# A change to a kernel

A Trainium2 kernel in raw Bass. Each change is traced through the code before it is run; then its result is given, and at the end why.

## The inputs

From the reference program:

~~~python
kernel_name = 'mk_macaron_d1_jaxref_r8_3e8491'
~~~

The reference program's inputs, by name, type and shape:

~~~text
L0_attn_x: float32 [8, 256, 256]
L0_attn_wq_idx: float32 [256, 2048]
L0_attn_wk_idx: float32 [256, 128]
L0_attn_w_iw: float32 [256, 16]
L0_attn_wq: float32 [256, 2048]
L0_attn_wk: float32 [256, 128]
L0_attn_wv: float32 [256, 128]
L0_attn_wo: float32 [2048, 256]
L0_ffn_gate_w: float32 [256, 8]
L0_ffn_w_gate: float32 [8, 256, 176]
L0_ffn_w_up: float32 [8, 256, 176]
L0_ffn_w_down: float32 [8, 176, 256]
L0_ffn_sw_gate: float32 [256, 352]
L0_ffn_sw_up: float32 [256, 352]
L0_ffn_sw_down: float32 [352, 256]
~~~

## The kernel

This version passes the check below. Parts that the changes do not touch are left out, as marked.

~~~python
import numpy as np
import concourse.bass as bass
import concourse.mybir as mybir
from contextlib import ExitStack
T = 2048
D = 256
NG = 4
GT = 512
NH = 16
# ... lines 10 to 15 stand in the diff
SCALE = float(128) ** -0.5
EPS = 1e-5
def segments(c):
    out, at = [], 128 * c
    while at < 128 * (c + 1):
        e = at // HE
        end = min(128 * (c + 1), HE * (e + 1))
# ... lines 23 to 32 stand in the diff
    ctx = ExitStack()
    with ctx:
# ... lines 35 to 63 stand in the diff
            prog[eng].append((fn, list(waits), None, 0))
        def pe(sem, waits, mms):
            for n, (o, l, r, start, stop) in enumerate(mms):
                def fn(e, o=o, l=l, r=r, start=start, stop=stop):
                    return e.matmul(o, l, r, start=start, stop=stop, skip_group_check=True)
                w = waits if n == 0 else ()
                if n == len(mms) - 1:
                    return op("pe", fn, w, sem)
                quiet("pe", fn, w)
        def three(o, pairs, first=True, last=True):
            seq = [q for lh, ll, rh, rl in pairs for q in ((lh, rh), (lh, rl), (ll, rh))]
            return [(o, a, b, first and i == 0, last and i == len(seq) - 1) for i, (a, b) in enumerate(seq)]
        def f(ap):
            return ap.bitcast(f32)
        def copy(eng, o, i, waits, sem=None):
            if eng == "act":
                return op("act", lambda e: e.activation(o, i, ACT.Copy), waits, sem)
            return op(eng, lambda e: e.tensor_copy(o, i), waits, sem)
        def tt(eng, o, a, b, alu, waits, sem=None):
            return op(eng, lambda e: e.tensor_tensor(o, a, b, alu), waits, sem)
        def load(dst, src, waits, sem):
# ... lines 85 to 91 stand in the diff
        def weight(src, n, dst, waits=(), eh="act", el="dve"):
            s = nst[0] % 2
            nst[0] += 1
            t = load(stage[:, s, 0:n], src, stage_free[s], f"w{s}")
            hi, lo = dst[:, 0:n], dst[:, n:2 * n]
            a = copy(eh, hi, stage[:, s, 0:n], [t, *waits], "split_" + eh)
            b = tt(el, lo, stage[:, s, 0:n], f(hi), ALU.subtract, [a], "split_" + el)
            stage_free[s] = [b]
            return b
        def norm(g, ready, xn, xn_free, eng="dve"):
            for i in range(4):
                t = op("dve", lambda e, i=i: e.bn_stats(st[:, i, :], X[:, 4 * g + i, :]), ready if i == 0 else [])
            for i in range(4):
                t = op("dve", lambda e, i=i: e.bn_aggr(mv[:, i, :], st[:, i, :]), [t] if i == 0 else [])
            a, b, y, v = nt[:, :, 0], nt[:, :, 1], nt[:, :, 3], mv[:, :, 1]
            t = op("dve", lambda e: e.tensor_scalar(a, v, EPS, None, ALU.add), [t])
            t = op("dve", lambda e: e.tensor_scalar(b.bitcast(i32), a.bitcast(i32), 1, None,
                                                    ALU.logical_shift_right), [t])
            t = op("dve", lambda e: e.tensor_scalar(y.bitcast(i32), b.bitcast(i32), -1.0, float(0x5f3759df),
                                                    ALU.mult, ALU.add), [t])
            for _ in range(3):
                t = tt(eng, b, y, y, ALU.mult, [t])
                t = tt(eng, b, b, a, ALU.mult, [t])
                t = op(eng, lambda e: e.tensor_scalar(b, b, -0.5, 1.5, ALU.mult, ALU.add), [t])
                t = tt(eng, y, y, b, ALU.mult, [t])
            for i in range(4):
                t = op(eng, lambda e, i=i: e.tensor_scalar(xn[:, i, :], X[:, 4 * g + i, :], mv[:, i, 0:1],
                                                           nt[:, i, 3:4], ALU.subtract, ALU.mult),
# ... lines 120 to 131 stand in the diff
                    else:
# ... lines 133 to 143 stand in the diff
            GH = sb(f"GH{n}", [128, 3, GT], f32r, fs)
            GL = sb(f"GL{n}", [128, 3, GT], f32r, fs)
            CB = sb(f"CB{n}", [128, 4, GT], f32, fs)
            LG = sb(f"LG{n}", [128, 4, NE], f32, fs)
            EX = sb(f"EX{n}", [128, 4, NE], f32, fs)
            G1 = sb(f"G1{n}", [128, 4, NE * NE], f32, fs)
# ... lines 150 to 157 left out
            GB, UB, YB, RB = (0, 1), (2, 3), (4, 5), (6, 7)
            s_free, tm_free, cb_free = [[], []], [[], []], [[] for _ in range(4)]
            gh_free = [[], [], []]
            ncb = [0]
            XR = {}
            comb = {}
# ... lines 164 to 175 stand in the diff
                mms = [(PS[6][:, NE * i:NE * i + NE], xf[:, dc, 128 * i:128 * i + 128], gw[:, dc, :], dc == 0, dc == 1)
                       for i in range(4) for dc in range(2)]
                tg = pe("pe_gate", [ta, t_gw] + free[6], mms)
                XR[g] = (ta, th, tl, tp, [tg, tl])
                lg = PS[6][:, 0:32].rearrange("p (t e) -> p t e", e=NE)
# ... lines 181 to 201 left out
                t = op("dve", lambda e: e.reciprocal(sm[:], sm[:]), [t])
                t = tt("dve", EX[:], EX[:], bc(sm), ALU.mult, [t])
                t = op("dve", lambda e: e.scalar_tensor_tensor(EX[:], RK[:], 2.0, EX[:], ALU.is_lt, ALU.mult), [t])
                lg_free[0] = [t]
# ... lines 206 to 212 stand in the diff
                ct_free[0] = [comb[g]]
            def combine_rows(g, c):
                k = ncb[0] % 4
                ncb[0] += 1
                for i, (p, rows, e) in enumerate(segments(c)):
                    src = scratch[NG * n + g].rearrange("(t e) q -> e t q", e=NE)[e:e + 1, :, :]
# ... lines 219 to 226 stand in the diff
                fetch(i)
            prep_route(0)
            tasks = [(g, i) for g in range(NG) for i in range(NC)]
            cbs = {}
            routed = [(g, i) for g, i in tasks if ORDER[i] < 11]
            down_q = {}
            def down(g, i, tok, k3):
                c = ORDER[i]
                w = slots[c]
                for a in range(4):
                    y = PS[YB[a // 2]][:, 256 * (a % 2):256 * (a % 2) + 256]
                    sl = slice(128 * a, 128 * a + 128)
                    mms = [(y, GH[:, k3, sl], w[:, 512:768]), (y, GH[:, k3, sl], w[:, 1280:1536]),
                           (y, GL[:, k3, sl], w[:, 512:768])]
                    mms = [(*m, i == 0 and a % 2 == 0 and q == 0, i == NC - 1 and q == 2) for q, m in enumerate(mms)]
                    wts = [*tok] if a == 0 else []
                    if i == 0:
                        wts = wts + free[YB[a // 2]]
                    t = pe("pe_down", wts, mms)
                gh_free[k3] = [t]
                if i == NC - 1:
                    for b in range(2):
                        xs = X[:, 4 * g + 2 * b:4 * g + 2 * b + 2, :]
                        y = PS[YB[b]][:, :].rearrange("p (t d) -> p t d", d=D)
                        tx = op("dve", lambda e, xs=xs, y=y: e.scalar_tensor_tensor(xs, y, 0.5, xs, ALU.mult, ALU.add),
                                [t], "xres")
                        free[YB[b]] = [tx]
# ... lines 254 to 260 stand in the diff
                    if g == 0 and i + ahead < NC:
                        fetch(i + ahead)
                    if i == 0 and g > 0:
                        for r in range(4):
# ... lines 265 to 299 left out
                if g is not None and g + 1 < NG:
# ... lines 301 to 304 left out
                    elif i == 6:
                        prep_route(g + 1)
                    elif i == 10:
                        prep_comb(g + 1)
# ... lines 309 to 314 stand in the diff
        def fetch1(n):
            c = ORDER[n]
            wt1[c] = weight(wf_in[c], 768, slots1[c])
            if n in (2, 5, 8):
# ... lines 319 to 329 left out
        xres = [None] * NG
        xn = xf[:, :, :].rearrange("p c (t d) -> p (c t) d", d=D)
        XR, normed = {}, {}
        def into_attention(i, free, xn_free):
            if i == 3:
                normed[0] = norm(0, [xres[0]], xn, xn_free)
# ... lines 336 to 342 stand in the diff
        fs = ExitStack()
        A = lambda name, shape, dt=f32: sb(name, shape, dt, fs)
        PTH = R1[:, 16384:17152].rearrange("p (h n) -> p h n", h=2)
        PTL = R1[:, 17152:17920].rearrange("p (h n) -> p h n", h=2)
        OH, OL = R1[:, 17920:18432], R1[:, 18432:18944]
# ... lines 348 to 354 left out
        VH, VL = A("VH", [128, 4, 128], f32r), A("VL", [128, 4, 128], f32r)
# ... lines 356 to 365 left out
        R = A("R", [128, 2, 384])
        I = A("I", [128, 768])
        IW = A("IW", [128, 4, NH])
        QIF = A("QIF", [128, 2, 128])
        QB, SB_, TB, OB, YB = 0, (1, 2), (3, 4), 5, (6, 7)
        free = {k: list(v) for k, v in free1.items()}
        t_wq = [weight(wq_in[k], 512, R1[:, 1024 * k:1024 * k + 1024], edge, "pool", "pool") for k in range(8)]
        t_wo = [weight(wo_in[k], 512, R1[:, 8192 + 1024 * k:8192 + 1024 * k + 1024], edge, "pool", "pool") for k in range(8)]
        xn_free = [[]]
# ... lines 375 to 468 left out
        def head(g, h, wsrc, wtok, F, H, L, wf_, sem, bank=QB):
# ... lines 470 to 476 left out
            t = pe(sem, [th, tl, wtok[k]] + free[bank], three(PS[bank][:, :], pairs))
            p2 = PS[bank][:, :].rearrange("p (b z n) -> p b z n", b=2, z=2)
            t1 = copy("act", F, p2[:, :, 0, :], [t] + rf[wf_], sem + "f")
            t2 = copy("act", H, p2[:, :, 1, :], rf[wf_], sem + "h")
            t3 = tt("dve", L, p2[:, :, 1, :], f(H), ALU.subtract, [t2] + rf[wf_], sem + "l")
            free[bank] = [t3]
            if h == NH - 1 and sem == "pe_q":
                xbuf_free[b] = [t]
            return [t1, t2, t3]
        def products(bank, b, F, H, L, KXF, KXH, KXL, waits, sem):
# ... lines 487 to 490 left out
            return pe(sem, waits + free[bank], mms)
# ... lines 492 to 524 left out
        SMT, PTT, OT, YT = {}, {}, {}, {}
# ... lines 526 to 561 left out
        def normalise(U):
# ... lines 563 to 573 left out
            SMT[U] = list(ts.values())
        def flip_p(U):
            k = U % 2
            for i in range(2):
# ... lines 578 to 584 stand in the diff
                    else:
                        quiet("pe", fn, w)
                th = copy("act", PTH[:, i, :], o[:, 0:384], [t] + rf["pt"], "pth")
                tl = tt("dve", PTL[:, i, :], o[:, 0:384], f(PTH[:, i, :]), ALU.subtract, [th] + rf["pt"], "ptl")
# ... lines 589 to 610 left out
        def wo(U):
# ... lines 612 to 630 left out
            rf["o"] = [t]
            if j == 7:
                xs = X[:, 4 * g + 2 * b:4 * g + 2 * b + 2, :]
                y = PS[bank][:, :].rearrange("p (t d) -> p t d", d=D)
# ... lines 635 to 646 stand in the diff
        idx_project(0, 0)
        for h in range(NH):
            if h + 1 < NH:
                idx_project(0, h + 1)
# ... lines 651 to 676 left out
        for U in range(64):
# ... lines 678 to 741 left out
            if u == 13:
                if g + 1 < NG:
                    pend = topk(g + 1)
                if g + 2 < NG:
                    flip_group(g + 2)
# ... lines 747 to 760 stand in the diff
            if U < 66:
                pv(U - 2)
            if U < 65:
                flip_p(U - 1)
        fs.close()
# ... lines 766 to 775 stand in the diff
        def run(e, name):
            seen = {}
            for fn, waits, sem, inc in prog[name]:
                for s, v in waits:
# ... lines 780 to 783 left out
                if sem is not None:
                    ins.then_inc(sems[sem], inc)
# ... lines 786 to 802 left out
def kernel(**inputs):
# ... lines 804 to 810 left out
    def chunked(w, s):
        w = _np.concatenate([w.transpose(1, 0, 2).reshape(D, NE * HE), s, _np.zeros((D, 32), w.dtype)], axis=1)
        return halves(w).reshape(128, 2, NC, 128).transpose(2, 0, 1, 3).reshape(NC, 128, 256)
    down = _np.concatenate([a["ffn_w_down"].reshape(NE * HE, D), a["ffn_sw_down"],
                            _np.zeros((32, D), a["ffn_w_down"].dtype)], axis=0).reshape(NC, 128, D)
    wf = _np.concatenate([chunked(a["ffn_w_gate"], a["ffn_sw_gate"]), chunked(a["ffn_w_up"], a["ffn_sw_up"]), down],
# ... lines 817 to 829 stand in the diff
        "wq_in": by_pairs(a["attn_wq"]),
        "wo_in": a["attn_wo"].reshape(8, 2, 128, D).transpose(0, 2, 1, 3).reshape(8, 128, 512),
    }
    nc = _bacc.Bacc("TRN2", target_bir_lowering=False, num_devices=1)
    args = []
    for name in arrays:
        arrays[name] = _np.ascontiguousarray(arrays[name])
        args.append(nc.dram_tensor(name, arrays[name].shape, _mybir.dt.from_np(arrays[name].dtype),
                                   kind="ExternalInput").ap())
    args.append(nc.dram_tensor("out_0", (T, D), _mybir.dt.float32, kind="ExternalOutput").ap())
# ... lines 840 to 842 left out
~~~

## The check

Each version is built for the chip and then run in the instruction-level simulator with its race detector on. The run must end, and the outputs must be finite and agree with the reference within bounds. A version can fail by a data race, a semaphore race, a deadlock, NaN or inf, wrong values, a read of memory that it has not written, or a refusal by the build. The simulator fills memory that was never written with NaN and refuses most reads of bytes that still belong to an earlier tile.

## Change 1, to the kernel above

~~~diff
--- before.py
+++ after.py
@@ -10,6 +10,9 @@
 NE = 8
 HE = 176
 NC = 14
+NT = 23
+BLOCK = 2432
+PLACES = [21504 + 4608, 21504 + 7040, 0, 2432, 4864, 8192, 10624, 13056]
 ORDER = [11, 12, 13, 0, 1, 2, 3, 4, 5, 6, 7, 8, 9, 10]
 NEG = -1e30
 MARK = -3e38
@@ -23,10 +26,11 @@
         out.append((at - 128 * c, end - at, e))
         at = end
     return out
-def macaron_kernel(nc, x, ident_in, less_in, gw_in, wf_in, wqi_in, ws_in, wiw_in, wq_in, wo_in, out):
+def macaron_kernel(nc, x, cst_in, row_in, tok_in, less_in, gw_in, wf_in, wex_in, wqi_in, ws_in, wiw_in, wq_in, wo_in, out):
     f32 = mybir.dt.float32
     f32r = mybir.dt.float32r
     i32 = mybir.dt.int32
+    u32 = mybir.dt.uint32
     ALU = mybir.AluOpType
     ACT = mybir.ActivationFunctionType
     AX = mybir.AxisListType
@@ -35,29 +39,49 @@
         def sb(name, shape, dt=f32, stack=ctx):
             return stack.enter_context(nc.sbuf_tensor(name, shape, dt))
         X = sb("X", [128, 16, D])
-        R1 = sb("R1", [128, 21504], f32r)
-        R2 = sb("R2", [128, 9728], f32r)
+        RR = sb("RR", [128, 31232], f32r)
+        R1, R2 = RR[:, 0:21504], RR[:, 21504:31232]
         stage = sb("stage", [128, 2, 768])
         xf = sb("xf", [128, 2, GT])
         xh = sb("xh", [128, 2, 2, GT], f32r)
         xl = sb("xl", [128, 2, 2, GT], f32r)
-        ident = sb("ident", [128, 128])
+        cst = sb("cst", [128, 256])
+        ident, upper = cst[:, 0:128], cst[:, 128:256]
+        ones = sb("ones", [128, 128])
+        IDX = sb("IDX", [128, 2, 2, 8], u32)
+        OFF = sb("OFF", [1, 2, 24], i32)
+        IDT = sb("IDT", [128, 2, NT], u32)
+        TID = sb("TID", [128, 16])
+        zero = sb("zero", [NT, 128])
         gw = sb("gw", [128, 2, NE])
         wiw = sb("wiw", [128, 2, NH])
         st = sb("st", [128, 4, 6])
         mv = sb("mv", [128, 4, 2])
         nt = sb("nt", [128, 4, 4])
         PS = [ctx.enter_context(nc.psum_tensor(f"ps{i}", [128, 512], f32)) for i in range(8)]
+        def dram(name, shape, dt=f32):
+            return nc.dram_tensor(name, shape, dt, kind="Internal").ap()
+        xnd = dram("xnd", [T, D])
+        tabs = [dram(f"tab{h}", [128 * NT, 1]) for h in range(2)]
+        ysd = [dram(f"ysd{h}", [128 * NT, D]) for h in range(2)]
         scratch = nc.dram_tensor("comb_scratch", [2 * NG, 32, 128], f32, kind="Internal").ap()
         prog = {e: [] for e in ("pe", "act", "dve", "pool", "sp")}
         count = {}
         last_of = {}
-        def op(eng, fn, waits=(), sem=None):
-            inc = 16 if eng == "sp" else 1
+        def carve(arena, at, shape):
+            v = arena[:, at:at + int(np.prod(shape))]
+            if len(shape) == 2:
+                v = v.rearrange("p (a b) -> p a b", b=shape[1])
+            elif len(shape) == 3:
+                v = v.rearrange("p (a b c) -> p a b c", b=shape[1], c=shape[2])
+            return v
+        def op(eng, fn, waits=(), sem=None, dma=False):
+            inc = 16 if eng == "sp" or dma else 1
             if sem is None:
                 sem = eng
             count[sem] = count.get(sem, 0) + inc
-            last_of[eng] = (sem, count[sem])
+            if not dma:
+                last_of[eng] = (sem, count[sem])
             prog[eng].append((fn, list(waits), sem, inc))
             return (sem, count[sem])
         def quiet(eng, fn, waits=()):
@@ -85,7 +109,7 @@
             return op("sp", lambda e: e.dma_start(dst, src), waits, sem)
         XT = [None] * NG
         XT[0] = load(X[:, 0:4, :], x[0:512, :].rearrange("(t p) d -> p t d", p=128), [], "x0")
-        t_id = load(ident[:], ident_in, [], "c0")
+        t_id = load(cst[:], cst_in, [], "c0")
         t_gw = load(gw[:], gw_in.rearrange("p (c e) -> p c e", c=2), [], "c1")
         stage_free = [[], []]
         nst = [0]
@@ -120,12 +144,12 @@
                        [t] + xn_free if i == 0 else [], "xn_" + eng)
             return t
         xbuf_free = [[], []]
-        def flip(g, xn, t_xn, banks, bank_free):
+        def flip(g, xn, t_xn, banks, bank_free, xf_free=()):
             pts = []
             for dc in range(2):
                 for i in range(4):
                     o, s = PS[banks[dc]][:, 128 * i:128 * i + 128], xn[:, i, 128 * dc:128 * dc + 128]
-                    fn = lambda e, o=o, s=s: e.transpose(o, s, ident[:])
+                    fn = lambda e, o=o, s=s: e.transpose(o, s, ident)
                     w = ([t_xn, t_id] if dc == 0 else []) + bank_free[dc] if i == 0 else []
                     if i == 3:
                         pts.append(op("pe", fn, w, "pe_xt"))
@@ -133,11 +157,11 @@
                         quiet("pe", fn, w)
             b = g % 2
             for dc in range(2):
-                ta = copy("act", xf[:, dc, :], PS[banks[dc]][:, :], [pts[1]], "xf")
+                ta = copy("act", xf[:, dc, :], PS[banks[dc]][:, :], [pts[1], *xf_free], "xf")
             th = copy("dve", xh[:, b, :, :], xf[:, :, :], [ta] + xbuf_free[b], "xh")
             tl = tt("dve", xl[:, b, :, :], xf[:, :, :], f(xh[:, b, :, :]), ALU.subtract, [th], "xl")
             return ta, th, tl, pts[1]
-        def ffn(n, res_ready, slots, wt, on_group, tail_loads, fetch, ahead, bank_free, ready0=None, hook=None):
+        def ffn(n, res_ready, slots, wt, on_group, tail_loads, fetch, ahead, bank_free, hook=None):
             xn = xf[:, :, :].rearrange("p c (t d) -> p (c t) d", d=D)
             S = sb(f"S{n}", [128, 2, GT], f32, fs)
             TM = sb(f"TM{n}", [128, 2, GT], f32, fs)
@@ -164,12 +188,9 @@
             lg_free, ct_free = [[]], [[]]
             nt_, rt = {}, {}
             def prep_norm(g):
-                nt_[g] = norm(g, res_ready(g), xn, XR[g - 1][4] if g else [], "pool" if n else "dve")
+                nt_[g] = norm(g, res_ready(g), xn, XR[g - 1][4] if g else [], "dve")
             def prep_flip(g):
-                if g == 0 and ready0:
-                    XR[g] = ready0
-                else:
-                    XR[g] = flip(g, xn, nt_[g], RB, [free[6], free[7]])
+                XR[g] = flip(g, xn, nt_[g], RB, [free[6], free[7]])
                 free[6] = free[7] = free[7] + [XR[g][0]]
             def prep_route(g):
                 ta, th, tl, tp = XR[g]
@@ -206,7 +227,7 @@
                 rt[g] = t
             def prep_comb(g):
                 t = pe("pe_gate", [rt[g], t_id] + free[7],
-                       [(PS[7][0:32, 0:128], EX[:, :, :].rearrange("p t e -> p (t e)"), ident[:], True, True)])
+                       [(PS[7][0:32, 0:128], EX[:, :, :].rearrange("p t e -> p (t e)"), ident, True, True)])
                 t = copy("act", CT[:], PS[7][0:32, 0:128], [t] + ct_free[0])
                 free[7] = [t]
                 comb[g] = load(scratch[NG * n + g], CT[:], [t], f"cs{g % 2}")
@@ -219,8 +240,7 @@
                     t = load(CB[p:p + rows, k, :].rearrange("p (t q) -> p t q", q=128),
                              src.to_broadcast([rows, 4, 128]), [comb[g]] + cb_free[k], f"cb{k}")
                 return k, t
-            if not ready0:
-                prep_norm(0)
+            prep_norm(0)
             fetch(0)
             prep_flip(0)
             for i in range(1, ahead):
@@ -254,7 +274,7 @@
                     on_group(g, tx)
                 return t
             last = None
-            for s, (g, i) in enumerate(tasks + [None, None]) if False else enumerate(tasks + [(None, None)] * 2):
+            for s, (g, i) in enumerate(tasks + [(None, None)] * 2):
                 if g is not None:
                     c = ORDER[i]
                     w = slots[c]
@@ -309,6 +329,348 @@
                 if g == NG - 1 and hook:
                     hook(i, free, XR[g][4])
             return free, [last]
+        def gather(dst, src, idx, waits, sem):
+            return op("pool", lambda e: e.indirect_dma_start(
+                out=dst, out_offset=None, in_=src, in_offset=bass.IndirectOffsetOnAxis(ap=idx, axis=0)),
+                waits, sem, dma=True)
+        t_ones = op("pool", lambda e: e.memset(ones[:], 1.0), [])
+        t_zero = op("pool", lambda e: e.memset(zero[:], 0.0), [])
+        t_tid = load(TID[:], tok_in, [], "c4")
+        zeroed = [load(tabs[h].rearrange("(a p) o -> a (p o)", p=128), zero[:], [t_zero], f"z{h}") for h in range(2)]
+        class Moe:
+            def __init__(self, FA, RA, base, ready, on_group, bank_free, edge, eng):
+                self.ready, self.on_group, self.eng = ready, on_group, eng
+                self.free = {k: list(bank_free.get(k, [])) for k in range(8)}
+                self.edge = edge
+                F = lambda at, *shape: carve(FA, at, shape)
+                self.SM_ = F(0, 2, GT)
+                self.TM = F(1024, 2, GT)
+                self.XS = F(0, 4, D)
+                self.S = F(1024, 2, 176)
+                self.G = F(1376, 2, 176)
+                self.YS = F(2048, 2, D)
+                self.GA = F(2560, 2, 2, D)
+                self.XN = F(base, 4, D)
+                b = base + 1024
+                v = {}
+                for name, shape in (("LG", (8, NE)), ("EX", (8, NE)), ("SEL", (8, NE)), ("C", (8, NE)), ("MS", (8, NE)),
+                                    ("CS", (9, NE)), ("RK", (8, NE)), ("NTI", (NE,)), ("NTF", (NE,)), ("BE", (NE,)),
+                                    ("IB", (NE,)), ("mx", (8,)), ("sm", (8,)), ("SH", (8,)), ("SS", (8,)),
+                                    ("G1", (4, 64)), ("G2", (4, 64)), ("ROW", (248,)), ("W2", (32,)),
+                                    ("SL", (2, 128))):
+                    v[name] = F(b, *shape)
+                    b += int(np.prod(shape))
+                assert b <= FA.shape[1], b
+                self.LG, self.EX, self.SEL, self.C, self.MS = v["LG"], v["EX"], v["SEL"], v["C"], v["MS"]
+                self.CS, self.RK, self.NTI, self.NTF, self.BE = v["CS"], v["RK"], v["NTI"], v["NTF"], v["BE"]
+                self.IB, self.mx, self.sm, self.SH, self.SS = v["IB"], v["mx"], v["sm"], v["SH"], v["SS"]
+                self.G1, self.G2, self.ROW, self.W2, self.SL = v["G1"], v["G2"], v["ROW"], v["W2"], v["SL"]
+                self.GH = carve(RA, 0, (3, GT))
+                self.GL = carve(RA, 1536, (3, GT))
+                self.XTH = carve(RA, 0, (3, D))
+                self.XTL = carve(RA, 768, (3, D))
+                self.GTH = carve(RA, 1536, (2, D))
+                self.GTL = carve(RA, 2048, (2, D))
+                self.t_row = load(self.ROW, row_in, edge, "row")
+                self.XR, self.nt = {}, {}
+                self.xn_free, self.xf_free = list(edge), []
+                self.lg = {}
+                self.stored = []
+                self.sm_free = [list(edge), list(edge)]
+                self.tm_free = [list(edge), list(edge)]
+                self.gh_free = [list(edge) for _ in range(3)]
+                self.xs_free = [list(edge) for _ in range(4)]
+                self.xt_free = [list(edge) for _ in range(3)]
+                self.s_free = [list(edge), list(edge)]
+                self.gt_free = [list(edge), list(edge)]
+                self.ys_free = [list(edge), list(edge)]
+                self.ga_free = [list(edge), list(edge)]
+                self.off, self.idt, self.idx, self.w2, self.tab = {}, {}, {}, {}, {}
+                self.ysd = {}
+                self.left = {g: 5 for g in range(NG)}
+                self.experts = []
+                self.wrote = {}
+            def norm(self, g):
+                self.nt[g] = norm(g, self.ready(g) + self.edge, self.XN, self.xn_free, self.eng)
+                t = load(xnd[512 * g:512 * g + 512, :].rearrange("(t p) d -> p t d", p=128), self.XN,
+                         [self.nt[g]], f"xnd{g % 2}")
+                self.stored.append(t)
+                self.xn_free = [t]
+            def flip(self, g):
+                free = self.free
+                self.XR[g] = flip(g, self.XN, self.nt[g], (6, 7), [free[6], free[7]], self.xf_free)
+                free[6] = free[7] = [self.XR[g][0]]
+                self.xn_free = self.xn_free + [self.XR[g][3]]
+            def logits(self, g):
+                free, o = self.free, 4 * (g % 2)
+                ta, th, tl, tp = self.XR[g]
+                mms = [(PS[6][:, NE * i:NE * i + NE], xf[:, dc, 128 * i:128 * i + 128], gw[:, dc, :], dc == 0, dc == 1)
+                       for i in range(4) for dc in range(2)]
+                tg = pe("pe_gate", [ta, t_gw] + free[6], mms)
+                self.xf_free = [tg, tl]
+                LG, G1, G2 = self.LG[:, o:o + 4, :], self.G1, self.G2
+                t = copy("dve", LG, PS[6][:, 0:32].rearrange("p (t e) -> p t e", e=NE), [tg] + self.lg.get("free", []))
+                free[6] = [t]
+                four = [128, 4, NE, NE]
+                j_ = LG.rearrange("p t (o e) -> p t o e", o=1).to_broadcast(four)
+                e_ = LG.rearrange("p t (e o) -> p t e o", o=1).to_broadcast(four)
+                v = lambda a: a.rearrange("p t (e j) -> p t e j", j=NE)
+                t1 = tt("dve", v(G1), j_, e_, ALU.is_gt, [t])
+                t2 = tt("dve", v(G2), j_, e_, ALU.is_ge, [])
+                less = self.ROW[:, 184:248]
+                lb = less.rearrange("p (o n) -> p o n", o=1).to_broadcast([128, 4, 64])
+                t2 = tt("dve", G2, G2, lb, ALU.mult, [t2, self.t_row])
+                t2 = tt("dve", G1, G1, G2, ALU.max, [t2])
+                RK = self.RK[:, o:o + 4, :]
+                t2 = op("dve", lambda e: e.tensor_reduce(RK, v(G1), AX.X, ALU.add), [t2])
+                self.lg[g] = t2
+            def choose(self, h):
+                LG, EX, SEL, C, RK, mx, sm, CS = (self.LG, self.EX, self.SEL, self.C, self.RK, self.mx, self.sm, self.CS)
+                bc = lambda a: a.rearrange("p (t o) -> p t o", o=1).to_broadcast([128, 8, NE])
+                t = op("dve", lambda e: e.tensor_scalar(SEL, RK, 2.0, None, ALU.is_lt), [self.lg[2 * h + 1]])
+                tc = op("dve", lambda e: e.memset(CS[:, 0, :], 0.0), [])
+                ts = op("dve", lambda e: e.tensor_reduce(mx, LG, AX.X, ALU.max), [])
+                ts = tt("dve", EX, LG, bc(mx), ALU.subtract, [ts])
+                te = op("act", lambda e: e.activation(EX, EX, ACT.Exp), [ts])
+                for i in range(8):
+                    tc = tt("dve", CS[:, i + 1, :], CS[:, i, :], SEL[:, i, :], ALU.add, [tc, t])
+                tp = pe("pe_gate", [tc, t_id, t_ones] + self.free[6],
+                        [(PS[6][:, 0:72], ones[:], CS.rearrange("p t e -> p (t e)"), True, False),
+                         (PS[6][:, 0:64], upper, SEL.rearrange("p t e -> p (t e)"), False, True)])
+                t = op("dve", lambda e: e.tensor_reduce(sm, EX, AX.X, ALU.add), [te])
+                t = op("dve", lambda e: e.reciprocal(sm, sm), [t])
+                t = tt("dve", EX, EX, bc(sm), ALU.mult, [t])
+                t = op("dve", lambda e: e.scalar_tensor_tensor(C, EX, 0.5, SEL, ALU.mult, ALU.mult), [t])
+                self.placed = (tp, t)
+            def place(self, h):
+                SEL, C, MS, LG, NTI, NTF, BE, IB, SH, SS, ROW = (
+                    self.SEL, self.C, self.MS, self.LG, self.NTI, self.NTF, self.BE, self.IB, self.SH, self.SS, self.ROW)
+                tp, tw = self.placed
+                bc = lambda a: a.rearrange("p (t o) -> p t o", o=1).to_broadcast([128, 8, NE])
+                ts = lambda o, i, a, b, o1, o2, w: op("dve", lambda e: e.tensor_scalar(o, i, a, b, o1, o2), w)
+                nti = NTI.bitcast(i32)
+                t = ts(nti, PS[6][:, 64:72], 127.0, None, ALU.add, ALU.bypass, [tp])
+                t = ts(nti, nti, 7, None, ALU.logical_shift_right, ALU.bypass, [t])
+                t = copy("dve", NTF, nti, [t])
+                m = self.G1[:, 0, :].rearrange("p (e j) -> p e j", j=NE)
+                less = ROW[:, 184:248].rearrange("p (e j) -> p e j", j=NE)
+                t = tt("dve", m, less, NTF.rearrange("p (o j) -> p o j", o=1).to_broadcast([128, NE, NE]), ALU.mult, [t])
+                t = op("dve", lambda e: e.tensor_reduce(BE, m, AX.X, ALU.add), [t])
+                ti = tt("dve", IB, BE, NTF, ALU.add, [t])
+                t = ts(BE, BE, 128.0, 1.0, ALU.mult, ALU.add, [ti])
+                pos = PS[6][:, 0:64].rearrange("p (t e) -> p t e", e=NE)
+                t = tt("dve", MS, pos, BE.rearrange("p (o e) -> p o e", o=1).to_broadcast([128, 8, NE]), ALU.add, [t])
+                self.free[6] = [t]
+                t = tt("dve", MS, MS, SEL, ALU.mult, [t])
+                t1 = op("dve", lambda e: e.tensor_reduce(SH, MS, AX.X, ALU.max), [t])
+                t2 = op("dve", lambda e: e.tensor_reduce(SS, MS, AX.X, ALU.add), [])
+                idx = IDX[:, h, :, :]
+                t1 = ts(idx[:, 0, :], SH, -1.0, None, ALU.add, ALU.bypass, [t1])
+                t2 = op("dve", lambda e: e.scalar_tensor_tensor(idx[:, 1, :], SS, -1.0, SH, ALU.add, ALU.subtract), [t2])
+                self.idx[h] = t2
+                w2 = self.W2.rearrange("p (h k t) -> p h k t", h=2, k=2)
+                t = tt("dve", LG, MS, bc(SH), ALU.is_equal, [tw])
+                t = tt("dve", LG, LG, C, ALU.mult, [t])
+                t3 = op("dve", lambda e: e.tensor_reduce(w2[:, h, 0, :], LG, AX.X, ALU.add), [t])
+                t = tt("dve", C, C, LG, ALU.subtract, [t])
+                t = op("dve", lambda e: e.tensor_reduce(w2[:, h, 1, :], C, AX.X, ALU.add), [t])
+                self.w2[h] = t
+                cm = self.G2[0:1, :, :].rearrange("p a b -> p (a b)")[:, 0:7 * NT].rearrange("p (j e) -> p j e", e=7)
+                jv = ROW[0:1, 0:161].rearrange("p (j e) -> p j e", e=7)
+                ibv = IB[0:1, 0:7].rearrange("p (o e) -> p o e", o=1).to_broadcast([1, NT, 7])
+                st_ = ROW[0:1, 161:168].rearrange("p (o e) -> p o e", o=1).to_broadcast([1, NT, 7])
+                t = tt("dve", cm, ibv, jv, ALU.is_le, [t, self.t_row])
+                t = tt("dve", cm, cm, st_, ALU.mult, [t])
+                offf = self.EX[0:1, :, :].rearrange("p a b -> p (a b)")[:, 0:NT]
+                t = op("dve", lambda e: e.tensor_reduce(offf, cm, AX.X, ALU.add), [t])
+                self.off[h] = ts(OFF[0:1, h, 0:NT], offf, float(PLACES[0]), None, ALU.add, ALU.bypass, [t])
+                self.lg["free"] = [self.off[h]]
+                for i in range(8):
+                    for k in range(2):
+                        t = op("pool", lambda e, i=i, k=k: e.indirect_dma_start(
+                            out=tabs[h], out_offset=bass.IndirectOffsetOnAxis(ap=IDX[:, h, k, i:i + 1], axis=0),
+                            in_=TID[:, 8 * h + i:8 * h + i + 1], in_offset=None),
+                            [t1, self.idx[h], t_tid, zeroed[h]] if i + k == 0 else [], f"tab{h}", dma=True)
+                self.tab[h] = load(self.SL[0:NT, h, :], tabs[h].rearrange("(a p) o -> a (p o)", p=128), [t], f"slot{h}")
+            def turn_ids(self, h):
+                t = pe("pe_gate", [self.tab[h], t_id] + self.free[6],
+                       [(PS[6][:, 0:NT], self.SL[0:NT, h, :], ident[0:NT, 0:NT], True, True)])
+                t = copy("dve", IDT[:, h, :], PS[6][:, 0:NT], [t])
+                self.free[6] = self.idt[h] = [t]
+            def shared(self, groups, slots, wt, between):
+                free = self.free
+                tasks = [(g, i) for g in groups for i in range(3)]
+                queue = {}
+                for s, (g, i) in enumerate(tasks + [(None, None)] * 2):
+                    if g is not None:
+                        w = slots[i]
+                        ta, th, tl, tp = self.XR[g]
+                        b = g % 2
+                        toks = []
+                        for z in range(2):
+                            bk = 2 * z + s % 2
+                            pairs = [(w[:, z * 256 + dc * 128:z * 256 + dc * 128 + 128],
+                                      w[:, 768 + z * 256 + dc * 128:768 + z * 256 + dc * 128 + 128],
+                                      xh[:, b, dc, :], xl[:, b, dc, :]) for dc in range(2)]
+                            toks.append(pe("pe_gu", [th, tl, wt[i]] + free[bk], three(PS[bk][:, :], pairs)))
+                        if i == 2:
+                            xbuf_free[b] = [toks[1]]
+                        k2, k3 = s % 2, s % 3
+                        S, TM, GH, GL = self.SM_[:, k2, :], self.TM[:, k2, :], self.GH[:, k3, :], self.GL[:, k3, :]
+                        t = op("act", lambda e, S=S, gb=s % 2: e.activation(S, PS[gb][:, :], ACT.Silu),
+                               [toks[0]] + self.sm_free[k2], "silu")
+                        free[s % 2] = [t]
+                        t = tt("dve", TM, S, PS[2 + s % 2][:, :], ALU.mult, [t, toks[1]] + self.tm_free[k2])
+                        free[2 + s % 2] = [t]
+                        self.sm_free[k2] = [t]
+                        t1 = copy("act", GH, TM, [t] + self.gh_free[k3], "gh")
+                        t2 = tt("dve", GL, TM, f(GH), ALU.subtract, [t1, *self.gh_free[k3]], "gl")
+                        self.tm_free[k2] = [t2]
+                        queue[s] = (g, i, [t1, t2], k3)
+                    if s - 2 in queue:
+                        self.shared_down(slots, *queue.pop(s - 2))
+                    if between:
+                        between.pop(0)()
+                for lst in (self.xs_free, self.s_free, self.xt_free, self.gt_free):
+                    for q in lst:
+                        q += [last_of["dve"], last_of["pe"]]
+            def shared_down(self, slots, g, i, toks, k3):
+                w, free = slots[i], self.free
+                for a in range(4):
+                    bk = 4 + a // 2
+                    y = PS[bk][:, 256 * (a % 2):256 * (a % 2) + 256]
+                    sl = slice(128 * a, 128 * a + 128)
+                    mms = [(y, self.GH[:, k3, sl], w[:, 512:768]), (y, self.GH[:, k3, sl], w[:, 1280:1536]),
+                           (y, self.GL[:, k3, sl], w[:, 512:768])]
+                    mms = [(*m, i == 0 and a % 2 == 0 and q == 0, i == 2 and q == 2) for q, m in enumerate(mms)]
+                    wts = (toks if a == 0 else []) + (free[bk] if i == 0 else [])
+                    t = pe("pe_down", wts, mms)
+                self.gh_free[k3] = [t]
+                if i == 2:
+                    for b in range(2):
+                        xs = X[:, 4 * g + 2 * b:4 * g + 2 * b + 2, :]
+                        y = PS[4 + b][:, :].rearrange("p (t d) -> p t d", d=D)
+                        tx = op("dve", lambda e, xs=xs, y=y: e.scalar_tensor_tensor(xs, y, 0.5, xs, ALU.mult, ALU.add),
+                                [t] + [self.wrote[q] for q in (4 * g + 2 * b, 4 * g + 2 * b + 1) if q in self.wrote],
+                                "xres")
+                        free[4 + b] = [tx]
+                        self.wrote[4 * g + 2 * b] = self.wrote[4 * g + 2 * b + 1] = tx
+                    self.done(g, tx)
+            def done(self, g, t):
+                self.left[g] -= 1
+                if self.left[g] == 0:
+                    self.on_group(g, t)
+            def fetch_x(self, h, j):
+                k = j % 4
+                return gather(self.XS[:, k, :], xnd, IDT[:, h, j:j + 1],
+                              [*self.idt[h], *self.stored] + self.xs_free[k], f"xs{k}")
+            def sparse(self, h, between):
+                free = self.free
+                regs, xt, gt = {}, {}, {}
+                xs = {j: self.fetch_x(h, j) for j in range(3)}
+                def turn_x(j):
+                    k = j % 3
+                    for dc in range(2):
+                        fn = lambda e, dc=dc: e.transpose(PS[0][:, 128 * dc:128 * dc + 128],
+                                                          self.XS[:, j % 4, 128 * dc:128 * dc + 128], ident)
+                        if dc == 0:
+                            quiet("pe", fn, [xs[j], t_id] + free[0])
+                        else:
+                            t = op("pe", fn, [], "pe_t")
+                    self.xs_free[j % 4] = [t]
+                    th = copy("act", self.XTH[:, k, :], PS[0][:, 0:256], [t] + self.xt_free[k], "xth")
+                    tl = tt("dve", self.XTL[:, k, :], PS[0][:, 0:256], f(self.XTH[:, k, :]), ALU.subtract,
+                            [th] + self.xt_free[k], "xtl")
+                    free[0] = [tl]
+                    xt[j] = [th, tl]
+                def hidden(j):
+                    k, bk, ks = j % 3, 1 + j % 2, j % 2
+                    def take(e):
+                        regs[j] = e.value_load(OFF[0:1, h, j:j + 1], min_val=0, max_val=max(PLACES))
+                    prog["pe"].append((take, [self.off[h]], None, 0))
+                    seq = []
+                    for dc in range(2):
+                        H, L = (a[:, k, 128 * dc:128 * dc + 128] for a in (self.XTH, self.XTL))
+                        seq += [(H, 352 * dc), (H, 704 + 352 * dc), (L, 352 * dc)]
+                    for q, (l, o) in enumerate(seq):
+                        fn = lambda e, l=l, o=o, q=q: e.matmul(PS[bk][:, 0:352], l, RR[:, bass.ds(regs[j] + o, 352)],
+                                                               start=q == 0, stop=q == 5, skip_group_check=True)
+                        if q == 5:
+                            t = op("pe", fn, [], "pe_h")
+                        else:
+                            quiet("pe", fn, xt[j] + self.experts + free[bk] if q == 0 else [])
+                    self.xt_free[k] = [t]
+                    ts = op("act", lambda e: e.activation(self.S[:, ks, :], PS[bk][:, 0:176], ACT.Silu),
+                            [t] + self.s_free[ks], "silu")
+                    tm = tt("dve", self.G[:, ks, :], self.S[:, ks, :], PS[bk][:, 176:352], ALU.mult,
+                            [ts] + self.s_free[ks])
+                    free[bk] = [tm]
+                    gt[j] = [tm]
+                def turn_g(j):
+                    ks = j % 2
+                    for z in range(2):
+                        fn = lambda e, z=z: e.transpose(PS[3][0:88, 128 * z:128 * z + 128],
+                                                        self.G[:, ks, 88 * z:88 * z + 88], ident)
+                        if z == 0:
+                            quiet("pe", fn, gt[j] + free[3])
+                        else:
+                            t = op("pe", fn, [], "pe_t")
+                    self.s_free[ks] = [t]
+                    th = copy("act", self.GTH[0:88, ks, :], PS[3][0:88, 0:256], [t] + self.gt_free[ks], "gth")
+                    tl = tt("dve", self.GTL[0:88, ks, :], PS[3][0:88, 0:256], f(self.GTH[0:88, ks, :]), ALU.subtract,
+                            [th] + self.gt_free[ks], "gtl")
+                    free[3] = [tl]
+                    gt[j] = [th, tl]
+                def down(j):
+                    ks, bk = j % 2, 4 + j % 2
+                    seq = []
+                    for z in range(2):
+                        H, L = (a[0:88, ks, 128 * z:128 * z + 128] for a in (self.GTH, self.GTL))
+                        seq += [(H, 1408 + 256 * z), (H, 1920 + 256 * z), (L, 1408 + 256 * z)]
+                    for q, (l, o) in enumerate(seq):
+                        fn = lambda e, l=l, o=o, q=q: e.matmul(PS[bk][:, 0:256], l, RR[0:88, bass.ds(regs[j] + o, 256)],
+                                                               start=q == 0, stop=q == 5, skip_group_check=True)
+                        if q == 5:
+                            t = op("pe", fn, [], "pe_d")
+                        else:
+                            quiet("pe", fn, gt[j] + free[bk] if q == 0 else [])
+                    self.gt_free[ks] = [t]
+                    t = copy("dve" if j % 2 else "act", self.YS[:, ks, :], PS[bk][:, 0:256], [t] + self.ys_free[ks],
+                             "ys" + "ab"[j % 2])
+                    free[bk] = [t]
+                    t = load(ysd[h][128 * j:128 * j + 128, :], self.YS[:, ks, :], [t], f"yst{ks}")
+                    self.ys_free[ks] = [t]
+                    self.ysd[h, ks] = t
+                turn_x(0)
+                turn_x(1)
+                for j in range(NT + 2):
+                    if j + 3 < NT:
+                        xs[j + 3] = self.fetch_x(h, j + 3)
+                    if j < NT:
+                        hidden(j)
+                    if 0 <= j - 1 < NT:
+                        turn_g(j - 1)
+                    if j >= 2:
+                        down(j - 2)
+                    if j + 2 < NT:
+                        turn_x(j + 2)
+                    if between:
+                        between.pop(0)()
+                for lst in (self.sm_free, self.tm_free, self.gh_free):
+                    for q in lst:
+                        q += [last_of["dve"], last_of["pe"]]
+            def collect(self, h, i):
+                k, tile = i % 2, 8 * h + i
+                w2 = self.W2.rearrange("p (h k t) -> p h k t", h=2, k=2)
+                for r in range(2):
+                    t = gather(self.GA[:, k, r, :], ysd[h], IDX[:, h, r, i:i + 1],
+                               [self.ysd[h, 0], self.ysd[h, 1], self.idx[h]] + self.ga_free[k], f"ga{k}{r}")
+                    tx = op("dve", lambda e, r=r: e.scalar_tensor_tensor(
+                        X[:, tile, :], self.GA[:, k, r, :], w2[:, h, r, i:i + 1], X[:, tile, :], ALU.mult, ALU.add),
+                        [t, self.w2[h]] + ([self.wrote[tile]] if tile in self.wrote else []), "xres")
+                    self.wrote[tile] = tx
+                self.ga_free[k] = [tx]
+                self.done(tile // 4, tx)
         fs = ExitStack()
         slots1 = {c: R1[:, 1536 * c:1536 * c + 1536] for c in range(NC)}
         wt1 = {}
@@ -336,7 +698,7 @@
             if i == 7:
                 XR[0] = flip(0, xn, normed[0], (6, 7), [free[6], free[7]])
                 free[6] = free[7] = [XR[0][0]]
-        free1, last1 = ffn(0, lambda g: [XT[g]], slots1, wt1, after_group1, [], fetch1, 3, {}, None, into_attention)
+        free1, last1 = ffn(0, lambda g: [XT[g]], slots1, wt1, after_group1, [], fetch1, 3, {}, into_attention)
         t_iw, t_small, t_wqi = late["iw"], late["small"], late["wqi"]
         fs.close()
         edge = [last_of[e] for e in ("pe", "act", "dve")]
@@ -578,7 +940,7 @@
                 o = PS[TB[i]]
                 srcs = [SP[:, k, i, 0:128], SP[:, k, i, 128:256], SP[:, k, i, 256:384]]
                 for z, s_ in enumerate(srcs):
-                    fn = lambda e, o=o, z=z, s_=s_: e.transpose(o[:, 128 * z:128 * z + 128], s_, ident[:])
+                    fn = lambda e, o=o, z=z, s_=s_: e.transpose(o[:, 128 * z:128 * z + 128], s_, ident)
                     w = SMT[U] + free[TB[i]] if z == 0 else []
                     if z == 2:
                         t = op("pe", fn, w, "pe_t")
@@ -635,12 +997,14 @@
                 tx = tt("dve", xs, xs, y, ALU.add, [t], "xres")
                 free[bank] = [tx]
                 xres[g] = tx
-        slots2, wt2 = {}, {}
-        for n, c in enumerate(ORDER):
-            slots2[c] = R2[:, 1536 * n:1536 * n + 1536] if n < 6 else R1[:, 1536 * (n - 6):1536 * (n - 6) + 1536]
-        def fetch2(n):
-            if n >= 6:
-                wt2[ORDER[n]] = weight(wf_in[ORDER[n]], 768, slots2[ORDER[n]], q_edge if n < 11 else edge2)
+        slots2 = [R2[:, 1536 * i:1536 * i + 1536] for i in range(3)]
+        wt2, experts2 = [], []
+        def shared2(i, waits):
+            wt2.append(weight(wf_in[11 + i], 768, slots2[i], waits, "pool", "pool"))
+        def expert2(e, part, waits, eh="pool", el="pool"):
+            at = PLACES[e]
+            n, o = (704, 0) if part == 0 else (512, 704)
+            experts2.append(weight(wex_in[e][:, o:o + n], n, RR[:, at + 2 * o:at + 2 * o + 2 * n], waits, eh, el))
         project(0, 0)
         weights_of_heads(0)
         do_norm(1)
@@ -747,14 +1111,18 @@
                 if g == NG - 2:
                     r2_edge = [(s, count[s]) for s in ("pe_qi", "pe_k", "pe_v")]
             if g == NG - 1:
-                if u % 2 == 1 and u < 12:
-                    n = u // 2
-                    wt2[ORDER[n]] = weight(wf_in[ORDER[n]], 768, slots2[ORDER[n]],
-                                           [*r2_edge, ("pe_k", count["pe_k"]), ("pe_v", count["pe_v"])], "pool", "pool")
+                if 1 <= u < 15:
+                    r2 = [*r2_edge, ("pe_k", count["pe_k"]), ("pe_v", count["pe_v"])]
+                    if u % 2 == 1:
+                        if u < 6:
+                            shared2(u // 2, r2)
+                        else:
+                            expert2((u - 7) // 4, (u - 7) // 2 % 2, r2)
                 if u == 4:
                     t2n = norm(0, [xres[0]], xn, xn_free[0], "pool")
+                    t2s = load(xnd[0:512, :].rearrange("(t p) d -> p t d", p=128), xn, [t2n], "xnd0")
                 if u == 10:
-                    ready2 = flip(0, xn, t2n, SB_, [free[SB_[0]], free[SB_[1]]])
+                    ready2 = flip(0, xn, t2n, SB_, [free[SB_[0]], free[SB_[1]]], [t2s])
                     free[SB_[0]] = free[SB_[1]] = [ready2[0]]
         for U in (64, 65, 66):
             wo(U - 3)
@@ -766,10 +1134,39 @@
         q_edge = [("pe_q", count["pe_q"])]
         edge2 = [last_of[e] for e in ("pe", "act", "dve")]
         fs = ExitStack()
+        FA = sb("FA", [128, 6250], f32, fs)
+        RA = sb("RA", [128, 3072], f32r, fs)
         def store(g, t):
             outs.append(load(out[512 * g:512 * g + 512, :].rearrange("(t p) d -> p t d", p=128),
                              X[:, 4 * g:4 * g + 4, :], [t], f"out{g}"))
-        ffn(1, lambda g: [xres[g], *edge2], slots2, wt2, store, edge2, fetch2, 6, {k: edge2 for k in range(8)}, ready2)
+        m = Moe(FA, RA, 3584, lambda g: [xres[g]], store, {k: edge2 for k in range(8)}, edge2, "dve")
+        m.XR[0] = ready2
+        m.stored.append(t2s)
+        m.logits(0)
+        def nothing():
+            pass
+        def both(*fs):
+            def go():
+                for q in fs:
+                    q()
+            return go
+        load_E = [lambda e=e, p=p: expert2(e, p, q_edge if e < 5 else edge2, "act", "dve")
+                  for e in range(2, NE) for p in range(2)]
+        prep = [lambda: m.norm(1), lambda: m.flip(1), lambda: m.logits(1), lambda: m.choose(0), lambda: m.place(0),
+                lambda: m.norm(2), lambda: m.flip(2), lambda: m.logits(2), lambda: m.norm(3)]
+        LE = [load_E[2 * i:2 * i + 2] for i in range(6)]
+        fill = [both(p, *(LE[i] if i < 6 else [])) for i, p in enumerate(prep)]
+        m.shared([0], slots2, wt2, fill[:5])
+        fill = fill[5:]
+        m.shared([1], slots2, wt2, fill[:4])
+        m.shared([2], slots2, wt2, [lambda: m.flip(3), lambda: m.logits(3), lambda: m.choose(1),
+                                   both(lambda: m.place(1), lambda: m.turn_ids(0))])
+        m.experts = experts2
+        m.sparse(0, [])
+        m.turn_ids(1)
+        m.sparse(1, [nothing] * 4 + [q for i in range(8) for q in (lambda i=i: m.collect(0, i), nothing)])
+        m.shared([3], slots2, wt2, [both(lambda i=i: m.collect(1, 2 * i), lambda i=i: m.collect(1, 2 * i + 1))
+                                    for i in range(4)])
         fs.close()
         sems = {s: ctx.enter_context(nc.semaphore(f"s_{s}")) for s in count}
         block = ctx.enter_context(nc.Block())
@@ -817,13 +1214,23 @@
                          axis=2)
     def by_pairs(w):
         return halves(w).reshape(128, 2, 8, 2, 128).transpose(2, 0, 3, 1, 4).reshape(8, 128, 512)
+    gu = _np.concatenate([a["ffn_w_gate"], a["ffn_w_up"]], axis=2).reshape(NE, 2, 128, 2 * HE)
+    gu = gu.transpose(0, 2, 1, 3).reshape(NE, 128, 4 * HE)
+    dn = a["ffn_w_down"].reshape(NE, 2, 88, D).transpose(0, 2, 1, 3).reshape(NE, 88, 2 * D)
+    dn = _np.concatenate([dn, _np.zeros((NE, 40, 2 * D), dn.dtype)], axis=1)
+    wex = _np.concatenate([gu, dn], axis=2)
+    less = _np.arange(NE)[None, :] < _np.arange(NE)[:, None]
+    row = _np.concatenate([_np.repeat(_np.arange(NT), 7), _np.diff(PLACES), _np.zeros(16), less.reshape(64)])
     arrays = {
         "x_in": a["attn_x"].reshape(T, D),
-        "ident_in": _np.eye(128, dtype=_np.float32),
+        "cst_in": _np.concatenate([_np.eye(128), _np.triu(_np.ones((128, 128)), 1)], axis=1).astype(_np.float32),
+        "row_in": _np.broadcast_to(row.astype(_np.float32), (128, 248)),
+        "tok_in": _np.arange(T, dtype=_np.float32).reshape(16, 128).T,
         "less_in": _np.broadcast_to((_np.arange(NE)[None, :] < _np.arange(NE)[:, None]).astype(_np.float32).reshape(1, 64),
                                     (128, 64)),
         "gw_in": halves(a["ffn_gate_w"]).reshape(128, 2 * NE),
         "wf_in": wf,
+        "wex_in": wex,
         "wqi_in": by_pairs(a["attn_wq_idx"]),
         "ws_in": _np.concatenate([halves(a[k]).reshape(128, 256) for k in ("attn_wk_idx", "attn_wk", "attn_wv")], axis=1),
         "wiw_in": halves(a["attn_w_iw"]).reshape(128, 2 * NH),
~~~

### Trace

1. Inventory, in diff order.
 - Constants: `NT = 23`, `BLOCK`, `PLACES`.
 - Signature: four new inputs, `ident_in` dropped.
 - Buffers: `RR` merges R1/R2; new `cst`, `ones`, `IDX`, `OFF`, `IDT`, `TID`, `zero`; DRAM `xnd`, `tabs`, `ysd`.
 - `op` gains `dma`; `flip` gains `xf_free`; `ffn` loses `ready0`.
 - Class `Moe`: banks 0-7, semaphores `tab`, `slot`, `xs`, `yst`, `ga`, `xnd`, `row`.
 - Attention tail: `shared2`/`expert2` loads, `t2s` store, `flip(..., [t2s])`.
 - Final phase: `FA`, `RA`, schedule of shared/sparse/collect.
 - Host arrays.

2. Arguments. The signature order x, cst, row, tok, less, gw, wf, wex, wqi, ws, wiw, wq, wo matches the dictionary order. `row` is 161+7+16+64 = 248, the width of `ROW`, and `ROW[:, 184:248]` is `less`. These agree.

3. Space in the last phase. X 16384, RR 124928, stage 6144, xf 4096, xh and xl 16384, cst 1024, ones 512, IDX 128, OFF 192, IDT 184, TID 64, zero 512, gw/wiw/st/mv/nt 384: 170936. FA is 25000 and RA 12288, total 208224. The Trainium skill's SBUF page gives about 208 KiB usable, so about 4,600 bytes remain. Moe's carve ends at 4608+1568 = 6176, below 6250. The attention total cannot be formed; its growth is about 2.1 KB.

4. Weight places. e=0 sits at 26112..28544 and e=1 at 28544..30976, above the shared slots, which end at 21504+4608 = 26112. e=2..4 fill R1 0..7296, inside wq (0..8192), and wait `q_edge`; e=5..7 fill 8192..15488, inside wo, and wait `edge2`. Trips u=1,3,5 give shared 0,1,2; u=7,9,11,13 give (0,0),(0,1),(1,0),(1,1). The waits carry `r2_edge` and the `pe_k`/`pe_v` counts, as before. The highest dynamic read is 28544+1920+256+256 = 30976, below 31232.

5. Layout of an expert. Part 0 has n=704: hi at 0, lo at 704; `hidden` reads 352*dc and 704+352*dc. Part 1 starts at 1408: hi 1408+256z, lo 1920+256z, as `down` reads. Host `gu` puts d=128*dc+p on partition p, gate then up; `dn` puts 88 rows per z. The numbers meet.

6. Does t2s race with the flip that overwrites xf? `flip(0, xn, t2n, SB_, ..., [t2s])` makes both ACT copies wait on `[pts[1], *xf_free]`, so neither the transposes nor the store are overtaken. SP waits on a pool norm whose weight loads were issued earlier on SP; no cycle.

7. Group rotation. shared([0]) has five slots: norm1, flip1, logits1, choose0, place0. shared([1]) has norm2, flip2, logits2, norm3. flip2 writes `xh[:, 0]` after `xbuf_free[0]` was set by shared([0]) at i==2. flip3 comes in shared([2]), after shared([1]) set `xbuf_free[1]`. norm3 writes XN under `xn_free`, the norm2 store plus flip2's transposes. logits(2) writes LG under `lg["free"]` = `off[0]`. The temporaries mv/nt were last read by pool in `t2n` (st by DVE's `bn_aggr`); DVE has waited on the flip behind it through `th`.

8. Routing values. `CS` holds per-partition prefixes over tiles; `ones` sums them over partitions, and `upper`, ones above the diagonal, adds earlier partitions. Columns 64..71 are totals. The first matmul has start and the second accumulates onto columns it wrote, legal under the PSUM rule. NTF = (total+127)>>7; 2048 pairs give at most 16+7 = 23 blocks. MS = pos+128*base+1, SH is the larger slot+1, SS−1−SH is the smaller slot. `LG, MS, bc(SH), ALU.is_equal, [tw]` waits only on an older token; is SH complete? The IDX operations ahead on the same queue wait on t1 and t2, which covers SH. Closed. `OFF`: an expert with IB ≤ j adds its difference, giving the right entry of PLACES exactly. The 0.5 in C and the unnormalised top two match the old code.

9. Bank 6 from choose to place. `free[6]` is not refreshed in choose; could another writer enter? The only work between them is shared tasks on banks 0-5. place sets it after the `MS` read, whose token is later than the totals read. `turn_ids` then waits on it.

10. Scatters. Sixteen per half go on `tab{h}`, only the first with waits, in pool order. The SP load waits for 256, the sum of all increments, so no partial count can satisfy it. The DMA page warns of repeated indices; slots are distinct, so targets are distinct addresses. `zeroed[h]` precedes them, so empty slots read token 0. Whether the race detector sees scattered rows or the whole tensor is not shown.

11. Aliasing. XS lies over SM_, S and G over TM, XTH/XTL over GH, GTH/GTL over GL. Could a gather overtake a shared reader? After each `shared`, the lists gain `last_of["dve"]` and `last_of["pe"]`; the last such operations are `xres` after the final `pe_down`, behind ACT's `gh` through t1. After `sparse`, the final `pe_d` and DVE token guard the reverse. YS and GA overlap nothing.

12. Sparse by hand. j=0: fetch 3, hidden 0 (bank 1), turn_x(2). j=1: hidden 1 (bank 2), turn_g(0) on bank 3. j=2: hidden 2, turn_g(1), down(0) on bank 4. j=24: down(22). Fetch j+3 uses slot (j+3)%4, freed by turn_x(j−1), already emitted. Each bank returns through `free`; ACT and DVE reads of one bank are chained (th before tl, ts before tm). `regs[j]` is set by `take` ahead of its uses, after waiting `off[h]`. Expert tokens are waited whole. Transpose shapes are [128,128] and [128,88]→[88,128].

13. DRAM rows. `stored` holds all four tokens before sparse(0). Stores on `yst{ks}` are serial because the next copy waits `ys_free[ks]`; collect waits both final tokens, j=22 and j=21, so all 2944 rows exist. The `ga{k}{r}` gathers wait for the previous consumer, so that semaphore has one in flight.

14. X and output. Collect waits `wrote[tile]`; shared([3]) finishes at s=4, after all eight collects at s=0..3, and waits `wrote[12..15]`. Each group counts 4 tiles + 1 shared = 5 before `store`, on an `xres` token later than all its writes. Sparse(1) has 20 callbacks in 25 trips.

15. Legality. Pool touches no PSUM; DMAs touch SBUF and DRAM only; PSUM writes are fp32. `value_load` on PE and `run`'s handling of its result lie partly in lines left out; `take` is queued like `quiet`, with no increment.

16. Weighing. No printed line yields a definite fault. Risks that remain are a conservative reading of the sixteen unordered scatters as a race (B), and a builder or space refusal (H). The riskiest new access is the XS gather over SM_, closed by `q += [last_of["dve"], last_of["pe"]]`. The forecast is a pass.

Verdict before the run: it passes the check (chance of passing: 74 in 100).

### Result

The version passed the check.

## Why change 1 passed

A near version failed with a data race:

~~~text
RaceCondition: Single-core race (core 0)
READ(X) without proper synchronization with prior op WRITE(X) which is DVE instruction #2618, but this READ is only synchronized with DVE instructions through #2617.
Prior Instruction I-17828 : DVE TensorScalarPtr wait:S[s_xres]>=53 out=[dt.float32@X_set+3840:[[4096, 128], [1, 256]]] in=[dt.float32@FA_set+3328:[[6250, 128], [1, 256]], dt.float32@FA_set+5919:[[6250, 128], [1, 1]], dt.float32@X_set+3840:[[4096, 128], [1, 256]]] op0=AluOpType.mult reverse0=False op1=AluOpType.add reverse1=False apply_transpose=False is_tensor_scalar_addr=False is_scalar_tensor_tensor=True is_tensor_tensor_scan=False negate_second_output=False  update:S[s_xres]++1
[cut]
~~~

From that version to this one:

~~~diff
--- before.py
+++ after.py
@@ -390,4 +390,5 @@
                 self.left = {g: 5 for g in range(NG)}
                 self.experts = []
+                self.wrote = {}
             def norm(self, g):
                 self.nt[g] = norm(g, self.ready(g) + self.edge, self.XN, self.xn_free, self.eng)
@@ -551,6 +552,8 @@
                         y = PS[4 + b][:, :].rearrange("p (t d) -> p t d", d=D)
                         tx = op("dve", lambda e, xs=xs, y=y: e.scalar_tensor_tensor(xs, y, 0.5, xs, ALU.mult, ALU.add),
-                                [t], "xres")
+                                [t] + [self.wrote[q] for q in (4 * g + 2 * b, 4 * g + 2 * b + 1) if q in self.wrote],
+                                "xres")
                         free[4 + b] = [tx]
+                        self.wrote[4 * g + 2 * b] = self.wrote[4 * g + 2 * b + 1] = tx
                     self.done(g, tx)
             def done(self, g, t):
@@ -665,6 +668,6 @@
                     tx = op("dve", lambda e, r=r: e.scalar_tensor_tensor(
                         X[:, tile, :], self.GA[:, k, r, :], w2[:, h, r, i:i + 1], X[:, tile, :], ALU.mult, ALU.add),
-                        [t, self.w2[h]] + ([self.prior] if r else []), "xres")
-                    self.prior = tx
+                        [t, self.w2[h]] + ([self.wrote[tile]] if tile in self.wrote else []), "xres")
+                    self.wrote[tile] = tx
                 self.ga_free[k] = [tx]
                 self.done(tile // 4, tx)
~~~

The version holds because every update of `X` by `Moe` waits for the previous `Moe` writer of the same tile. The weak place is the end of `m.shared([3], ...)`: at s=3 `collect(1, 7)` adds into tile 15, and at s=4 `shared_down` reads and rewrites tiles 12 to 15 on the same engine.

The near version kept only `[t]` there. Its message names the write: `X_set+3840` is tile 15 (15·256), `FA_set+3328` is `GA` with k=1, r=1 (2560+512+256), and 5919 is W2's entry 31. So #2618 is the second add of `collect(1, 7)`. The reader is cut. After that add only the `scalar_tensor_tensor` of `shared_down` for b=1 and the store of group 3 read tile 15, and the store waits for that update, so the reader is the `scalar_tensor_tensor`. That engine had waited only through #2617, likely the r=0 add awaited through `self.prior`.

Now `self.wrote[tile] = tx` records each add, and `[self.wrote[q] for q in (4 * g + 2 * b, 4 * g + 2 * b + 1) if q in self.wrote]` makes the reader wait. `collect` waits the same way on an earlier `shared_down`.

The deciding rule is in the message and the skill's VectorE page: queue order does not make a same-engine read-after-write safe; a semaphore does. The near version on a chip: not run.

The trace in hindsight. The forecast was right. Step 14 decided it: it places the eight collects at s=0..3, the final update at s=4, and names the wait on `wrote[12..15]`. Step 16 ranked the `XS` gather as riskiest, while the near run failed on `X`.

Two false statements to note, both harmless. The first is in step 9, "The only work between them is shared tasks on banks 0-5". `both(p, *(LE[i] if i < 6 else []))` also runs two `expert2` loads between `choose(0)` and `place(0)`; they touch no PSUM. The second is in step 11: after `shared([0])` the last VectorE operation is not `xres` but the split of an `expert2` load queued behind `place(0)`. After `shared([2])`, just before `sparse(0)`, it is `xres` as the step says.

Recounted and right: 208224 bytes, about 4,600 left, 6176 columns, 23 blocks, 256 increments, 2944 rows, 20 callbacks.

The pass settles step 10's scatter doubt, step 3's space and step 15's `value_load` in the build and simulator. Step 15 rested partly on left-out lines.

To carry over. When a change adds a second kind of in-place update to an accumulator on the same VectorE queue, check that each update waits on the last writer of the same tile, whichever routine issued it, because queue order does not cover a read-after-write.
